# A change to a kernel

A Trainium2 kernel in Tile for eight cores. Each change is traced through the code before it is run; then its result is given, and at the end why.

## The inputs

From the reference program:

~~~python
kernel_name = 'mk_hybrid_d1_jaxref_r8_0e3858'
~~~

The reference program's inputs, by name, type and shape, before any split over the cores:

~~~text
L0_attn_a_hidden_states: bfloat16 [4, 1024, 128]
L0_attn_a_Wq: bfloat16 [128, 128]
L0_attn_a_bq: bfloat16 [128]
L0_attn_a_Wk: bfloat16 [128, 128]
L0_attn_a_bk: bfloat16 [128]
L0_attn_a_Wv: bfloat16 [128, 128]
L0_attn_a_bv: bfloat16 [128]
L0_attn_a_Wo: bfloat16 [128, 128]
L0_attn_a_bo: bfloat16 [128]
L0_attn_b_Wq: bfloat16 [128, 128]
L0_attn_b_bq: bfloat16 [128]
L0_attn_b_Wk: bfloat16 [128, 128]
L0_attn_b_bk: bfloat16 [128]
L0_attn_b_Wv: bfloat16 [128, 128]
L0_attn_b_bv: bfloat16 [128]
L0_attn_b_Wo: bfloat16 [128, 128]
L0_attn_b_bo: bfloat16 [128]
L0_ffn_gate_w: bfloat16 [32, 128]
L0_ffn_gate_bias: bfloat16 [32]
L0_ffn_expert_gate: bfloat16 [32, 64, 128]
L0_ffn_expert_up: bfloat16 [32, 64, 128]
L0_ffn_expert_down: bfloat16 [32, 128, 64]
L0_ffn_shared_gate: bfloat16 [128, 128]
L0_ffn_shared_up: bfloat16 [128, 128]
L0_ffn_shared_down: bfloat16 [128, 128]
~~~

## The kernel

This version passes the check below.

~~~python
from contextlib import ExitStack
import numpy as np
import ml_dtypes
import concourse.bass as bass
import concourse.tile as tile
from concourse import mybir
from concourse.libnrt import (
    PhysicalAddress,
    get_dma_mask_from_physical,
    logical_to_physical_core_id,
)
from concourse.kernels.custom_comms.operand import DstId, remote_transfer
F32 = mybir.dt.float32
F32R = mybir.dt.float32r
BF16 = mybir.dt.bfloat16
F16 = mybir.dt.float16
I32 = mybir.dt.int32
ACT = mybir.ActivationFunctionType
ALU = mybir.AluOpType
AX = mybir.AxisListType
NC = 8
S, E = 1024, 128
OWN = 512
LH, RH = 25, 9
NK = LH + OWN + RH
QB = 86
NB = 6
SCALE = 8.0 ** -0.5
NEG = -1e30
def input_shard_spec():
    return {"L0_attn_a_hidden_states": (("core_a", "core_b"), None, None)}
def _block(b):
    nq = min(QB, OWN - QB * b)
    return nq, nq + LH + RH
def _mask_table():
    m = np.zeros((2, QB, NB, 128), np.float32)
    for hf in range(2):
        for b in range(NB):
            nq, nk = _block(b)
            i = hf * OWN + QB * b + np.arange(nq)[:, None]
            j = hf * OWN + QB * b - LH + np.arange(nk)[None, :]
            cs = i // 10 * 10
            ce = np.minimum(cs + 10, S)
            ok = ((j >= cs) & (j < ce)) | ((j >= i - 25) & (j < cs))
            ok &= (j >= 0) & (j < S)
            m[hf, :nq, b, :nk] = np.where(ok, 0.0, NEG)
    return m.reshape(2, QB, NB * 128).astype(ml_dtypes.bfloat16)
def _const_f32():
    c = np.zeros((128, 132), np.float32)
    c[:, :128] = np.eye(128)
    for j in range(4):
        c[:, 128 + j] = (np.arange(128) // 8) % 4 == j
    return c
def _selector():
    m = np.zeros((32, 16, 128), np.float16)
    for pr in range(16):
        m[2 * pr, pr, 0:64] = 1
        m[2 * pr + 1, pr, 64:128] = 1
    return m.reshape(32, 16 * 128)
def kernel(tc, ins, outs):
    nc = tc.nc
    out = outs[0]
    g = lambda k: ins["L0_" + k]
    V, A, P, T = nc.vector, nc.scalar, nc.gpsimd, nc.tensor
    pid = nc.partition_id()
    hf = pid % 2
    x_in = g("attn_a_hidden_states")
    mask_d = nc.inline_tensor(_mask_table(), name="mask_tab")
    sel_d = nc.inline_tensor(_selector(), name="selector")
    cf_d = nc.inline_tensor(_const_f32(), name="const_f32")
    with (
        nc.allow_low_precision(reason="fp16/bf16 operands with fp32 accumulation"),
        nc.allow_non_contiguous_dma(reason="small bias loads"),
        tc.tile_pool(name="const", bufs=1) as cp,
        tc.tile_pool(name="work", bufs=2) as wp,
        tc.tile_pool(name="big", bufs=1) as bp,
        tc.tile_pool(name="rot3", bufs=3) as rp,
        tc.tile_pool(name="epool", bufs=5) as ep,
        tc.tile_pool(name="dram", bufs=2, space=bass.MemoryType.DRAM) as dp,
        tc.tile_pool(name="ps_s", bufs=3, space=bass.MemoryType.PSUM) as pss,
        tc.tile_pool(name="ps_m", bufs=1, space=bass.MemoryType.PSUM) as psm,
        tc.tile_pool(name="ps_a", bufs=1, space=bass.MemoryType.PSUM) as psa,
        ExitStack() as ctx,
    ):
        xs = bp.tile([128, OWN], F16, name="xs")
        xr = bp.tile([128, OWN], F16, name="xr")
        gas = [bp.tile([128, 8, 2, E], BF16, name=f"ga{hx}") for hx in range(2)]
        ctx.enter_context(tc.manual_schedule())
        xo = cp.tile([128, 4, E], BF16, name="xo")
        nc.sync.dma_start(
            out=xo[:].rearrange("p (h t) e -> p h (t e)", h=2),
            in_=x_in[0, bass.ds(hf * OWN, OWN), :].rearrange("(h p t) e -> p h (t e)", h=2, t=2))
        xh = cp.tile([LH + RH, E], BF16, name="xh")
        cf = cp.tile([128, 132], F32, name="cf")
        nc.scalar.dma_start(out=cf[:], in_=cf_d[:, :])
        nc.scalar.dma_start(out=xh[:], in_=x_in[0, OWN - LH:OWN + RH, :])
        ident = cf[:, 0:128]
        hms = cf[:, 128:132]
        nhalf = cp.tile([128, 8], F32, name="nhalf")
        V.memset(nhalf[:], -0.5)
        idb = cp.tile([128, 128], BF16, name="idb")
        wT, wn = {}, {}
        small = ("attn_a_Wk", "attn_a_Wv", "attn_a_Wq", "attn_a_Wo",
                 "ffn_gate_w", "ffn_shared_gate", "ffn_shared_up", "ffn_shared_down",
                 "attn_b_Wq", "attn_b_Wk", "attn_b_Wv", "attn_b_Wo")
        def load_w(eng, k):
            w = cp.tile([g(k).shape[0], 128], BF16, name=k + "_n")
            eng.dma_start(out=w[:], in_=g(k)[:, :])
            wn[k] = w
        load_w(nc.gpsimd, small[0])
        load_w(nc.scalar, small[1])
        load_w(nc.gpsimd, small[2])
        mk = cp.tile([QB, NB, 128], BF16, name="mk")
        nc.scalar.dma_start(
            out=mk[:],
            in_=mask_d[bass.ds(hf, 1), :, :].rearrange("o q (b k) -> (o q) b k", b=NB))
        bcol_b = cp.tile([128, 4], BF16, name="bcol_b")
        bcols = ("attn_a_bq", "attn_a_bv", "attn_b_bq", "attn_b_bk")
        nc.sync.dma_start(out=bcol_b[:, 0:1], in_=g(bcols[0])[:].unsqueeze(1))
        brow = cp.tile([128, 3, 128], BF16, name="brow")
        brows = ("attn_a_bo", "attn_b_bo", "attn_b_bv")
        dperm = dp.tile([16, 128, 2, 64], BF16, name="dperm")
        for s in range(2):
            nc.sync.dma_start(
                out=dperm[:, :, s], in_=g("ffn_expert_down").rearrange("(e s) h i -> s e h i", s=2)[s])
        egT = cp.tile([128, 16, 128], BF16, name="egT")
        nc.sync.dma_start_transpose(
            egT[:].rearrange("p e i -> p (e i)"), g("ffn_expert_gate").rearrange("e i h -> (e i) h"))
        euT = cp.tile([128, 16, 128], BF16, name="euT")
        nc.sync.dma_start_transpose(
            euT[:].rearrange("p e i -> p (e i)"), g("ffn_expert_up").rearrange("e i h -> (e i) h"))
        edT = cp.tile([128, 16, 128], BF16, name="edT")
        nc.sync.dma_start_transpose(
            edT[:].rearrange("p e h -> p (e h)"), dperm[:].rearrange("e h s i -> (e h) (s i)"))
        gb_b = cp.tile([128, 32], BF16, name="gb_b")
        sel = cp.tile([32, 16, 128], F16, name="sel_w")
        def late_loads():
            load_w(nc.gpsimd, small[3])
            nc.gpsimd.dma_start(out=bcol_b[:, 1:2], in_=g(bcols[1])[:].unsqueeze(1))
            nc.gpsimd.dma_start(out=brow[:, 0], in_=g(brows[0])[:].unsqueeze(0).to_broadcast([128, 128]))
            for k in small[4:]:
                load_w(nc.gpsimd, k)
            for i, k in list(enumerate(brows))[1:]:
                nc.gpsimd.dma_start(out=brow[:, i], in_=g(k)[:].unsqueeze(0).to_broadcast([128, 128]))
            nc.gpsimd.dma_start(out=gb_b[:], in_=g("ffn_gate_bias")[:].unsqueeze(0).to_broadcast([128, 32]))
            nc.gpsimd.dma_start(out=sel[:].rearrange("e p k -> e (p k)"), in_=sel_d[:, :])
            for i in range(2, 4):
                nc.gpsimd.dma_start(out=bcol_b[:, i:i + 1], in_=g(bcols[i])[:].unsqueeze(1))
        def transpose_w(keys, dts):
            ps = psm.tile([128, 512], F32, name="m")
            pb = ps[:].bitcast(BF16)
            for i, k in enumerate(keys):
                n = g(k).shape[0]
                T.transpose(pb[:, 128 * i:128 * i + n], wn[k][:], idb[:n, :n])
            for i, (k, dt) in enumerate(zip(keys, dts)):
                n = g(k).shape[0]
                w = cp.tile([128, n], dt, name=k)
                V.tensor_copy(w[:], pb[:, 128 * i:128 * i + n])
                wT[k] = w
        def ln_stats(src, n, t):
            st = wp.tile([128, 4, 6], F32, name="ln_st")
            mv = wp.tile([128, 4, 2], F32, name="ln_mv", bufs=4)
            for i in range(t):
                V.bn_stats(st[:n, i], src[:n, i])
            for i in range(t):
                V.bn_aggr(mv[:n, i], st[:n, i])
            rr = wp.tile([128, 4], F32, name="ln_rr", bufs=4)
            P.tensor_scalar(rr[:n, :t], mv[:n, :t, 1], 1e-5, 1.0, ALU.add, ALU.mult)
            P.tensor_tensor(rr[:n, :t], rr[:n, :t], nhalf[:n, :t], ALU.pow)
            return mv, rr
        def ln_apply(dst, src, n, t, mvrr):
            mv, rr = mvrr
            for i in range(t):
                V.tensor_scalar(dst[:n, i], src[:n, i], mv[:n, i, 0:1], rr[:n, i:i + 1],
                                ALU.subtract, ALU.mult)
        def small_ps():
            return psm.tile([128, 512], F32, name="m")
        def slot_ps():
            return pss.tile([128, 2, 512], F32, name="s")[:, 0]
        def moe_pre(xin, hx, bank=small_ps):
            src = xin[:, 2 * hx:2 * hx + 2]
            st = ln_stats(src, 128, 2)
            yield
            xl = wp.tile([128, 2, E], F32, name="xl_m")
            ln_apply(xl, src, 128, 2, st)
            ps = bank()
            for t in range(2):
                T.transpose(ps[:, 128 * t:128 * t + 128], xl[:, t], ident)
            xT32 = wp.tile([128, 256], F32, name="xT32")
            V.tensor_copy(xT32[:], ps[:, 0:256])
            xT16 = wp.tile([128, 256], F16, name="xT16")
            A.copy(xT16[:], ps[:, 0:256])
            yield xT16
            pl = bank()
            for t in range(2):
                T.matmul(pl[:, 32 * t:32 * t + 32], lhsT=xT32[:, 128 * t:128 * t + 128], rhs=gw[:],
                         start=True, stop=True, skip_group_check=True)
            th = wp.tile([128, 2, 32], F32, name="th")
            A.activation(th[:].rearrange("p t e -> p (t e)"), pl[:, 0:64], ACT.Tanh, scale=0.5)
            yield
            ch = wp.tile([128, 2, 32], F32, name="ch")
            V.scalar_tensor_tensor(out=ch[:], in0=th[:], scalar=0.5,
                                   in1=gbh[:].unsqueeze(1).to_broadcast([128, 2, 32]), op0=ALU.mult, op1=ALU.add)
            sco = wp.tile([128, 2, 32], F32, name="sco")
            P.tensor_scalar(sco[:], th[:], 0.5, 0.5, ALU.mult, ALU.add)
            mx = wp.tile([128, 2, 4, 8], F32, name="mx")
            for t in range(2):
                for gr in range(4):
                    V.max(mx[:, t, gr], ch[:, t, 8 * gr:8 * gr + 8])
            gs = wp.tile([128, 2, 8], F32, name="gs")
            V.memset(gs[:], -3e38)
            yield
            V.tensor_tensor(gs[:, :, 0:4].unsqueeze(3), mx[:, :, :, 0:1], mx[:, :, :, 1:2], ALU.add)
            gm = wp.tile([128, 2, 8], F32, name="gm")
            for t in range(2):
                V.max(gm[:, t], gs[:, t])
            gsel = wp.tile([128, 2, 4], F32, name="gsel")
            V.tensor_tensor(gsel[:], gs[:, :, 0:4], gm[:, :, 1:2].to_broadcast([128, 2, 4]), ALU.is_ge)
            mkd = wp.tile([128, 2, 32], F32, name="mkd")
            V.tensor_tensor(mkd[:].rearrange("p t (g e) -> p (t g) e", g=4),
                            ch[:].rearrange("p t (g e) -> p (t g) e", g=4),
                            gsel[:].rearrange("p t g -> p (t g)").unsqueeze(2).to_broadcast([128, 8, 8]),
                            ALU.mult)
            m8 = wp.tile([128, 2, 8], F32, name="m8")
            rep = wp.tile([128, 2, 32], F32, name="rep")
            for t in range(2):
                V.max(m8[:, t], mkd[:, t])
            for t in range(2):
                V.match_replace(rep[:, t], m8[:, t], mkd[:, t], -1e30)
            wk = wp.tile([128, 2, 32], F32, name="wk")
            sm = wp.tile([128, 2], F32, name="sm")
            for t in range(2):
                V.scalar_tensor_tensor(out=wk[:, t], in0=rep[:, t], scalar=-1e29, in1=sco[:, t],
                                       op0=ALU.is_lt, op1=ALU.mult, accum_out=sm[:, t:t + 1])
            V.tensor_scalar(sm[:], sm[:], 1e-20, 0.4, ALU.add, ALU.mult)
            V.reciprocal(sm[:], sm[:])
            for t in range(2):
                V.tensor_scalar(wk[:, t], wk[:, t], sm[:, t:t + 1], None, ALU.mult)
            yield
            pw = bank()
            for t in range(2):
                T.transpose(pw[0:32, 128 * t:128 * t + 128], wk[:, t], ident)
            wTs = wp.tile([32, 256], F16, name="wTs")
            V.tensor_copy(wTs[:], pw[0:32, 0:256])
            yield src, xT16, wTs
        def last(gen):
            for r in gen:
                pass
            return r
        def moe_hidden():
            return (wp.tile([128, 17, 256], F16, name="H"), wp.tile([128, 16, 256], F16, name="wB"))
        def w_dma(wTs, wB):
            wd = dp.tile([32, 256], F16, name="wd")
            nc.sync.dma_start(out=wd[:], in_=wTs[:])
            for s in range(2):
                nc.sync.dma_start(
                    out=wB[64 * s:64 * s + 64],
                    in_=wd[:].rearrange("(e s) t -> s e t", s=2)[s].unsqueeze(0).to_broadcast([64, 16, 256]))
        def w_pe(wTs, wB, k):
            sc = pss.tile([128, 2, 512], F32, name="s")
            for i in range(4):
                T.matmul(sc[:, i // 2, 256 * (i % 2):256 * (i % 2) + 256], lhsT=sel[:, 4 * k + i], rhs=wTs[:],
                         start=True, stop=True, skip_group_check=True)
            A.copy(wB[:, 4 * k:4 * k + 4].rearrange("p a b -> p (a b)"), sc[:].rearrange("p a b -> p (a b)"))
        def slot_mm(xT16, pp, evac):
            sc = pss.tile([128, 2, 512], F32, name="s")
            n = 2 if pp < 8 else 1
            for kk, (we, ws) in enumerate(((egT, sgT), (euT, suT))):
                for i in range(n):
                    lhsT = we[:, 2 * pp + i] if pp < 8 else ws[:]
                    T.matmul(sc[:, kk, 256 * i:256 * i + 256], lhsT=lhsT, rhs=xT16[:],
                             start=True, stop=True, skip_group_check=True)
            a = wp.tile([128, 512], F16, name="silu", bufs=6)
            A.activation(a[:, 0:256 * n], sc[:, 0, 0:256 * n], ACT.Silu)
            up = sc[:, 1, 0:256 * n]
            if evac:
                ub = wp.tile([128, 512], F16, name="up", bufs=6)
                A.copy(ub[:, 0:256 * n], up)
                up = ub[:, 0:256 * n]
            return a[:, 0:256 * n], up
        def slot_hu(H, pp, au):
            hp = H[:, 2 * pp:2 * pp + au[0].shape[1] // 256].rearrange("p a b -> p (a b)")
            V.tensor_tensor(hp, *au, ALU.mult)
        def moe_mul(eng, H, wB, pp):
            hp = H[:, 2 * pp:2 * pp + 2].rearrange("p a b -> p (a b)")
            eng.tensor_tensor(hp, hp, wB[:, 2 * pp:2 * pp + 2].rearrange("p a b -> p (a b)"), ALU.mult)
        def moe_down(H, acc, prs):
            for pr in prs:
                for t in range(2):
                    T.matmul(acc[:, 128 * t:128 * t + 128], lhsT=H[:, pr, 128 * t:128 * t + 128],
                             rhs=(edT[:, pr] if pr < 16 else sdT[:]),
                             start=(pr == 16 and t == 0), stop=(pr == 15), skip_group_check=True)
        def moe_out(dst, acc, src):
            V.tensor_tensor(dst[:].rearrange("p t e -> p (t e)"), acc[:, 0:256],
                            src.rearrange("p t e -> p (t e)"), ALU.add)
        def step(gen, n=1):
            for _ in range(n):
                r = next(gen, None)
            return r
        xlh = bp.tile([128, 1, E], F32, name="xl_h")
        xl = bp.tile([128, 4, E], F32, name="xl_a")
        st = ln_stats(xo, 128, 4)
        sth = ln_stats(xh[:].unsqueeze(1), LH + RH, 1)
        late_loads()
        V.tensor_copy(idb[:], ident)
        bcol = cp.tile([128, 4], F32, name="bcol")
        bqs = cp.tile([128, 1], F32, name="bqs")
        gbh = cp.tile([128, 32], F32, name="gbh")
        V.tensor_copy(bcol[:, 0:1], bcol_b[:, 0:1])
        transpose_w(small[0:3], [F32] * 3)
        ln_apply(xl, xo, 128, 4, st)
        ln_apply(xlh, xh[:].unsqueeze(1), LH + RH, 1, sth)
        xT = bp.tile([128, NK], F32, name="xT_a")
        pt = pss.tile([128, 2, 512], F32, name="s")
        for t in range(4):
            T.transpose(pt[:, 0, 128 * t:128 * t + 128], xl[:, t], ident)
        T.transpose(pt[:, 1, 0:LH + RH], xlh[:LH + RH, 0], ident[:LH + RH, :LH + RH])
        V.tensor_copy(xT[:, LH:LH + OWN].rearrange("f (h p t) -> f h t p", h=2, t=2),
                      pt[:, 0].rearrange("f (h t p) -> f h t p", h=2, t=2))
        A.copy(xT[:, 0:LH], pt[:, 1, 0:LH])
        A.copy(xT[:, LH + OWN:], pt[:, 1, LH:LH + RH])
        kT = bp.tile([128, NK], F32, name="kT_a")
        pk = pss.tile([128, 2, 512], F32, name="s")
        T.matmul(pk[:, 0], lhsT=wT["attn_a_Wk"][:], rhs=xT[:, 0:512], start=True, stop=True)
        T.matmul(pk[:, 1, 0:NK - 512], lhsT=wT["attn_a_Wk"][:], rhs=xT[:, 512:], start=True, stop=True)
        A.copy(kT[:, 0:512], pk[:, 0])
        A.copy(kT[:, 512:], pk[:, 1, 0:NK - 512])
        qm = bp.tile([128, 4, OWN], F32, name="qm_a")
        pq = pss.tile([128, 2, 512], F32, name="s")
        T.matmul(pq[:, 0], lhsT=wT["attn_a_Wq"][:], rhs=xT[:, LH:LH + OWN], start=True, stop=True)
        q32 = bp.tile([128, OWN], F32, name="q32_a")
        V.tensor_scalar(q32[:], pq[:, 0], bcol[:, 0:1], SCALE, ALU.add, ALU.mult)
        for j in range(4):
            V.tensor_scalar(qm[:, j], q32[:], hms[:, j:j + 1], None, ALU.mult)
        vb = bp.tile([128, NB, 16, 10], F32R, name="vb_a")
        on = cp.tile([128, NB, 16, 2], F32, name="ones_a")
        vp = bp.tile([128, 8, 4, 160], F16, name="vp")
        P.memset(vp[:].rearrange("p a b c -> p (a b c)"), 0.0)
        V.memset(on[:].rearrange("p b h d -> p (b h d)"), 1.0)
        V.tensor_copy(vb[:, :, :, 8:10], on[:])
        pv = pss.tile([128, 2, 512], F32, name="s")
        for b in range(NB):
            nq, nk = _block(b)
            T.matmul(pv[:nk, b // 4, 128 * (b % 4):128 * (b % 4) + 128], lhsT=xT[:, QB * b:QB * b + nk],
                     rhs=wT["attn_a_Wv"][:], start=True, stop=True, skip_group_check=True)
        for b0, b1, i in ((0, 4, 0), (4, 5, 1), (5, 6, 1)):
            nk = _block(b0)[1]
            c0 = 128 * (b0 % 4)
            V.tensor_copy(vb[:nk, b0:b1, :, 0:8].rearrange("p b h d -> p (b h) d"),
                          pv[:nk, i, c0:c0 + 128 * (b1 - b0)].rearrange("p (h d) -> p h d", d=8))
        oT = bp.tile([128, OWN], F32, name="oT_a")
        pes, os_ = {}, {}
        def a_qk(b):
            nq, nk = _block(b)
            q0 = QB * b
            pes[b] = wp.tile([128, 4, 4 * QB], F32R, name="pe")
            sc = [pss.tile([128, 2, 512], F32, name="s") for _ in range(2)]
            for j in range(4):
                for gg in range(4):
                    T.matmul(sc[gg // 2][:nk, gg % 2, j * nq:(j + 1) * nq],
                             lhsT=kT[32 * gg:32 * gg + 32, q0:q0 + nk],
                             rhs=qm[32 * gg:32 * gg + 32, j, q0:q0 + nq],
                             start=(j == 0), stop=False, skip_group_check=True)
            for gg in range(4):
                T.matmul(sc[gg // 2][:nk, gg % 2, 0:4 * nq], lhsT=mk[:nq, b, 0:nk],
                         rhs=idb[:nq, 0:nq].unsqueeze(1).to_broadcast([nq, 4, nq]),
                         start=False, stop=True, skip_group_check=True)
            for gp in range(2):
                A.activation(pes[b][:nk, 2 * gp:2 * gp + 2, 0:4 * nq], sc[gp][:nk, :, 0:4 * nq], ACT.Exp)
        def a_pv(b):
            nq, nk = _block(b)
            acc = psa.tile([128, 512], F32, name="a")
            for h in range(16):
                hw = min(16, h + 8)
                T.matmul(acc[:nq, h * 10:hw * 10],
                         lhsT=pes[b][:nk, h // 4, (h % 4) * nq:(h % 4 + 1) * nq],
                         rhs=vb[:nk, b, h:hw, :].rearrange("p h d -> p (h d)"),
                         start=True, stop=True, skip_group_check=True)
            av = acc[:nq, 0:160].rearrange("p (h d) -> p h d", d=10)
            rc = wp.tile([128, 16, 1], F32, name="rc")
            V.reciprocal(rc[:nq], av[:, :, 8:9])
            os_[b] = wp.tile([128, 16, 8], F32, name="o_a")
            V.tensor_tensor(os_[b][:nq], av[:, :, 0:8], rc[:nq].to_broadcast([nq, 16, 8]), ALU.mult)
        def a_tr(b):
            nq, nk = _block(b)
            pt = psm.tile([128, 512], F32, name="m")
            T.transpose(pt[:, 0:nq], os_[b][:nq].rearrange("p h d -> p (h d)"), ident[:nq, :nq])
            V.tensor_scalar(oT[:, QB * b:QB * b + nq], pt[:, 0:nq], bcol[:, 1:2], None, ALU.add)
        x1 = bp.tile([128, 4, E], F32, name="x1")
        def a_wo(hx):
            ps = psm.tile([128, 512], F32, name="m")
            for t in range(2):
                lhsT = oT[:].rearrange("f (h p t) -> f h t p", h=2, t=2)[:, hx, t]
                T.matmul(ps[:, 128 * t:128 * t + 128], lhsT=lhsT, rhs=wT["attn_a_Wo"][:],
                         start=True, stop=True, skip_group_check=True)
            V.tensor_tensor(x1[:, 2 * hx:2 * hx + 2].rearrange("p t e -> p (t e)"), ps[:, 0:256],
                            xb[:, 2 * hx:2 * hx + 2].rearrange("p t e -> p (t e)"), ALU.add)
        a_qk(0)
        transpose_w(small[3:4], [F32])
        a_qk(1)
        a_pv(0)
        xb = bp.tile([128, 4, E], F32, name="xb")
        P.tensor_tensor(xb[:], xo[:], brow[:, 0:1].to_broadcast([128, 4, 128]), ALU.add)
        for b in range(2, NB):
            a_qk(b)
            if b == 2:
                V.tensor_copy(bcol[:, 1:4], bcol_b[:, 1:4])
                V.tensor_scalar(bqs[:], bcol[:, 2:3], SCALE, None, ALU.mult)
                V.tensor_scalar(gbh[:], gb_b[:], 0.5, None, ALU.add)
            a_tr(b - 2)
            a_pv(b - 1)
            if b == 3:
                transpose_w(small[4:], [F32] + [BF16] * 6 + [F32])
                sgT, suT, sdT, gw = (wT["ffn_" + k] for k in ("shared_gate", "shared_up", "shared_down", "gate_w"))
            if b == 4:
                a_wo(0)
                p0 = moe_pre(x1, 0)
                step(p0)
        a_tr(NB - 2)
        xT0 = step(p0)
        a_pv(NB - 1)
        step(p0, 2)
        a_tr(NB - 1)
        a_wo(1)
        cc = ctx.enter_context(tc.collective(
            replica_groups=[list(range(NC))], sems=3, shared_outs=[xr[:], gas[0][:], gas[1][:]]))
        x2 = bp.tile([128, 4, E], F32, name="x2")
        x2b = bp.tile([128, 4, E], F32, name="x2b")
        qb = bp.tile([128, 4, OWN], F16, name="qm_b")
        kb = bp.tile([128, 2, OWN], F16, name="kT_b")
        def b_v(si, t0, n, ps):
            V.tensor_tensor(
                vp[:, 4 * si + t0:4 * si + t0 + n].rearrange("p t g (j c) -> p t (g j) c", c=40)[:, :, :, 0:8],
                ps.rearrange("p (t h d) -> p t h d", t=n, d=8),
                brow[:, 2].rearrange("p (h d) -> p h d", d=8).unsqueeze(1).to_broadcast([128, n, 16, 8]), ALU.add)
        def b_own(hx):
            c = slice(256 * hx, 256 * hx + 256)
            P.tensor_tensor(x2b[:, 2 * hx:2 * hx + 2], x2[:, 2 * hx:2 * hx + 2],
                            brow[:, 1:2].to_broadcast([128, 2, 128]), ALU.add)
            st = ln_stats(x2[:, 2 * hx:2 * hx + 2], 128, 2)
            yield
            xl = wp.tile([128, 2, E], F32, name="xl_m")
            ln_apply(xl, x2[:, 2 * hx:2 * hx + 2], 128, 2, st)
            ps = psm.tile([128, 512], F32, name="m")
            for t in range(2):
                T.transpose(ps[:, 128 * t:128 * t + 128], xl[:, t], ident)
            V.tensor_copy(xs[:, c], ps[:, 0:256])
            yield
            ps = pss.tile([128, 2, 512], F32, name="s")
            T.matmul(ps[:, 0, 0:256], lhsT=wT["attn_b_Wq"][:], rhs=xs[:, c], start=True, stop=True, skip_group_check=True)
            T.matmul(ps[:, 1, 0:256], lhsT=wT["attn_b_Wk"][:], rhs=xs[:, c], start=True, stop=True, skip_group_check=True)
            for t in range(2):
                T.matmul(ps[:, 0, 256 + 128 * t:384 + 128 * t], lhsT=xs[:, c][:, 128 * t:128 * t + 128],
                         rhs=wT["attn_b_Wv"][:], start=True, stop=True, skip_group_check=True)
            q16 = wp.tile([128, 256], F16, name="q16")
            A.activation(q16[:], ps[:, 0, 0:256], ACT.Identity, bias=bqs[:], scale=SCALE)
            A.activation(kb[:, 0, c], ps[:, 1, 0:256], ACT.Identity, bias=bcol[:, 3:4])
            for j in range(4):
                V.tensor_scalar(qb[:, j, c], q16[:], hms[:, j:j + 1], None, ALU.mult)
            b_v(0, 2 * hx, 2, ps[:, 0, 256:512])
            yield
        def moe_first(p0, p1, xT0):
            h0, h1 = moe_hidden(), moe_hidden()
            m0, m1 = {}, {}
            def a0(*pps):
                for pp in pps:
                    m0[pp] = slot_mm(xT0, pp, pp in (0, 1, 2, 3, 4, 5))
            def b0(*pps):
                for pp in pps:
                    slot_hu(h0[0], pp, m0[pp])
            step(p1)
            a0(8, 0)
            step(p0)
            a0(1)
            xT1 = step(p1)
            b0(8, 0)
            a0(2)
            step(p1)
            w_dma(step(p0)[2], h0[1])
            b0(1)
            a0(3, 4)
            step(p1)
            a0(5)
            step(p1)
            b0(2, 3)
            wTs1 = step(p1)[2]
            a0(6)
            b0(4, 5)
            a0(7)
            b0(6)
            m1[8] = slot_mm(xT1, 8, False)
            b0(7)
            for i in range(8):
                m1[i] = slot_mm(xT1, i, False)
                slot_hu(h1[0], (8, *range(8))[i], m1[(8, *range(8))[i]])
                moe_mul(P if i % 2 == 0 else V, *h0, i)
                if i in (1, 2, 3, 4):
                    w_pe(wTs1, h1[1], i - 1)
                if i >= 4:
                    moe_mul(P if i in (5, 6) else V, *h1, i - 4)
            slot_hu(h1[0], 7, m1[7])
            for i in range(4, 8):
                moe_mul(P if i == 4 else V, *h1, i)
            return h0, h1
        def moe_end(h, src, dst):
            acc = psa.tile([128, 512], F32, name="a")
            moe_down(h[0], acc, (16, *range(16)))
            moe_out(dst, acc, src)
        h0, h1 = moe_first(p0, moe_pre(x1, 1), xT0)
        moe_end(h0, x1[:, 0:2], x2[:, 0:2])
        o0, o1 = b_own(0), b_own(1)
        step(o0)
        moe_end(h1, x1[:, 2:4], x2[:, 2:4])
        step(o1)
        step(o0, 2)
        def send():
            for arm in tc.SwitchCoreId([mybir.EngineType.Pool], n=256):
                dst = logical_to_physical_core_id(arm.logical ^ 1, arm.node_id_4, trn_type="TRN2")
                pa = PhysicalAddress.from_phys(dst)
                mask = get_dma_mask_from_physical(arm.pa.phys, dst)
                cc.remote_dma_fused([remote_transfer(
                    dst_ids=[DstId(rid=pa.rid, pnc=pa.pnc)], dma_engine_mask=mask,
                    remote_sem=cc.sems[0].sem, src=xs[:], dst=xr[:])])
                cc.wait_inc(cc.sems[0], bin(mask).count("1"), acquire=[xr[:]])
        def kv_partner():
            ps = pss.tile([128, 2, 512], F32, name="s")
            T.matmul(ps[:, 0], lhsT=wT["attn_b_Wk"][:], rhs=xr[:], start=True, stop=True)
            for t in range(4):
                T.matmul(ps[:, 1, 128 * t:128 * t + 128], lhsT=xr[:, 128 * t:128 * t + 128],
                         rhs=wT["attn_b_Wv"][:], start=True, stop=True, skip_group_check=True)
            A.activation(kb[:, 1], ps[:, 0], ACT.Identity, bias=bcol[:, 3:4])
            b_v(1, 0, 4, ps[:, 1])
        units = [(qh, kt) for qh in range(2) for kt in range(8)]
        NU = len(units)
        es, ss, dns, pns, oaccs = {}, {}, {}, {}, {}
        x3 = bp.tile([128, 4, E], F32, name="x3")
        def qk(m):
            qh, kt = units[m // 2]
            p, si, t = m % 2, kt // 4, kt % 4
            if p == 0:
                es[m // 2] = ep.tile([128, 2, 2, 2, 2, 256], BF16, name="e")
            sc = [pss.tile([128, 2, 512], F32, name="s") for _ in range(2)]
            for jx in range(2):
                for gg in range(4):
                    T.matmul(sc[gg // 2][:, gg % 2, 256 * jx:256 * jx + 256],
                             lhsT=kb[32 * gg:32 * gg + 32, si, 128 * t:128 * t + 128],
                             rhs=qb[32 * gg:32 * gg + 32, 2 * p + jx, 256 * qh:256 * qh + 256],
                             start=True, stop=True, skip_group_check=True)
            for gp in range(2):
                A.activation(es[m // 2][:, p, gp].rearrange("p i j q -> p i (j q)"), sc[gp][:], ACT.Exp)
        def den(m):
            n, p = m // 2, m % 2
            if p == 0:
                dns[n] = psm.tile([128, 512], F32, name="m")
            for i in range(8):
                gp, gi, jx = i // 4, i // 2 % 2, i % 2
                T.matmul(dns[n][:, 0:256], lhsT=idb[:], rhs=es[n][:, p, gp, gi, jx],
                         start=(p == 0 and i == 0), stop=(p == 1 and i == 7))
            if p == 1:
                rcp = rp.tile([128, 256], BF16, name="rcp")
                dsb = rp.tile([128, 256], F32, name="dsb")
                V.tensor_copy(dsb[:], dns[n][:, 0:256])
                V.reciprocal(rcp[:], dsb[:])
                pns[n] = es[n][:].bitcast(F16)
                for u in range(4):
                    dst = pns[n][:, u // 2, u % 2].rearrange("p i j q -> p (i j) q")
                    src = es[n][:, u // 2, u % 2].rearrange("p i j q -> p (i j) q")
                    for eng, lo, hi in {2: ((V, 0, 2), (P, 2, 4)), 3: ((P, 0, 4),)}.get(u, ((V, 0, 4),)):
                        eng.tensor_tensor(dst[:, lo:hi], src[:, lo:hi],
                                          rcp[:].unsqueeze(1).to_broadcast([128, hi - lo, 256]), ALU.mult)
        def pv(n):
            qh, kt = units[n]
            if kt == 0:
                oaccs[qh] = psa.tile([128, 512], F32, name="a")
            for j in range(4):
                for gg in range(4):
                    T.matmul(oaccs[qh][32 * gg:32 * gg + 32, 0:256],
                             lhsT=vp[:, kt, gg, 32 * j:32 * j + 32], rhs=pns[n][:, j // 2, gg // 2, gg % 2, j % 2],
                             start=(kt == 0 and j == 0), stop=(kt == 7 and j == 3), skip_group_check=True)
            if kt == 7:
                obs[qh] = wp.tile([128, 256], F32, name="ob")
                V.tensor_copy(obs[qh][:], oaccs[qh][:, 0:256])
        obs = {}
        def wo(qh):
            ps = slot_ps()
            for t in range(2):
                T.matmul(ps[:, 128 * t:128 * t + 128], lhsT=obs[qh][:, 128 * t:128 * t + 128],
                         rhs=wT["attn_b_Wo"][:], start=True, stop=True, skip_group_check=True)
            V.tensor_tensor(x3[:, 2 * qh:2 * qh + 2].rearrange("p t e -> p (t e)"), ps[:, 0:256],
                            x2b[:, 2 * qh:2 * qh + 2].rearrange("p t e -> p (t e)"), ALU.add)
        qk(0)
        step(o1)
        for m in range(2 * NU):
            if m == 0:
                step(o1)
                send()
            if m == 7:
                kv_partner()
            if m + 1 < 2 * NU:
                qk(m + 1)
            if m % 2 == 0 and m >= 6:
                pv(m // 2 - 3)
            den(m)
            if m == 21:
                wo(0)
                p0 = moe_pre(x3, 0, slot_ps)
            if m == 25:
                step(p0)
        xT0 = step(p0)
        pv(NU - 3)
        pv(NU - 2)
        step(p0)
        pv(NU - 1)
        step(p0)
        wo(1)
        ov = out.rearrange("b (c h p t) e -> p (b c) h (t e)", c=2, h=2, t=2)
        ys = [bp.tile([128, 2, E], BF16, name=f"y{hx}") for hx in range(2)]
        def gather(hx):
            return cc.remote_dma_broadcast_einops(gas[hx][:], ys[hx][:], remote_sem=cc.sems[1 + hx],
                                                  repeat="R p t e -> S p R t e")
        def store(hx, inc):
            cc.wait_inc(cc.sems[1 + hx], inc, acquire=[gas[hx][:]])
            nc.sync.dma_start(out=ov[:, :, hx], in_=gas[hx][:].rearrange("p r t e -> p r (t e)"))
        h0, h1 = moe_first(p0, moe_pre(x3, 1, slot_ps), xT0)
        moe_end(h0, x3[:, 0:2], ys[0])
        i0 = gather(0)
        moe_end(h1, x3[:, 2:4], ys[1])
        i1 = gather(1)
        store(0, i0)
        store(1, i1)
~~~

## The check

Each version is built for the chip and then run in the instruction-level simulator with its race detector on. The run must end, and the outputs must be finite and agree with the reference within bounds. A version can fail by a data race, a semaphore race, a deadlock, NaN or inf, wrong values, a read of memory that it has not written, or a refusal by the build. The simulator fills memory that was never written with NaN and refuses most reads of bytes that still belong to an earlier tile. Tile gives a tile its slot at its first write; tiles of one tag take their slots in the order in which the code first writes them, while other ready work may be reordered; a deadlock over slots is found when the kernel is built.

## Change 1, to the kernel above

~~~diff
--- before.py
+++ after.py
@@ -27,6 +27,7 @@
 NB = 6
 SCALE = 8.0 ** -0.5
 NEG = -1e30
+SAFE = 60.0
 def input_shard_spec():
     return {"L0_attn_a_hidden_states": (("core_a", "core_b"), None, None)}
 def _block(b):
@@ -46,10 +47,11 @@
             m[hf, :nq, b, :nk] = np.where(ok, 0.0, NEG)
     return m.reshape(2, QB, NB * 128).astype(ml_dtypes.bfloat16)
 def _const_f32():
-    c = np.zeros((128, 132), np.float32)
+    c = np.zeros((128, 148), np.float32)
     c[:, :128] = np.eye(128)
     for j in range(4):
         c[:, 128 + j] = (np.arange(128) // 8) % 4 == j
+    c[:, 132:] = np.arange(128)[:, None] // 8 == np.arange(16)
     return c
 def _selector():
     m = np.zeros((32, 16, 128), np.float16)
@@ -91,7 +93,7 @@
             out=xo[:].rearrange("p (h t) e -> p h (t e)", h=2),
             in_=x_in[0, bass.ds(hf * OWN, OWN), :].rearrange("(h p t) e -> p h (t e)", h=2, t=2))
         xh = cp.tile([LH + RH, E], BF16, name="xh")
-        cf = cp.tile([128, 132], F32, name="cf")
+        cf = cp.tile([128, 148], F32, name="cf")
         nc.scalar.dma_start(out=cf[:], in_=cf_d[:, :])
         nc.scalar.dma_start(out=xh[:], in_=x_in[0, OWN - LH:OWN + RH, :])
         ident = cf[:, 0:128]
@@ -99,6 +101,9 @@
         nhalf = cp.tile([128, 8], F32, name="nhalf")
         V.memset(nhalf[:], -0.5)
         idb = cp.tile([128, 128], BF16, name="idb")
+        hblk = cp.tile([128, 16], BF16, name="hblk")
+        ones = cp.tile([128, 1], F32, name="ones")
+        V.memset(ones[:], 1.0)
         wT, wn = {}, {}
         small = ("attn_a_Wk", "attn_a_Wv", "attn_a_Wq", "attn_a_Wo",
                  "ffn_gate_w", "ffn_shared_gate", "ffn_shared_up", "ffn_shared_down",
@@ -173,6 +178,31 @@
             for i in range(t):
                 V.tensor_scalar(dst[:n, i], src[:n, i], mv[:n, i, 0:1], rr[:n, i:i + 1],
                                 ALU.subtract, ALU.mult)
+        def safe_heads(sq_q, sq_k, bank):
+            nq, n = len(sq_q), len(sq_q) + len(sq_k)
+            ps = bank()
+            for i, sq in enumerate((*sq_q, *sq_k)):
+                T.matmul(ps[:, 16 * i:16 * i + 16], lhsT=sq, rhs=hblk[:], start=True, stop=True, skip_group_check=True)
+            mx = wp.tile([128, 2, 16], F32, name="sh_mx")
+            for i, (lo, hi) in enumerate(((0, nq), (nq, n))):
+                V.tensor_reduce(mx[:, i], ps[:, 16 * lo:16 * hi].rearrange("p (t h) -> p h t", h=16),
+                                axis=AX.X, op=ALU.max)
+            yield
+            ps = bank()
+            for i in range(2):
+                T.transpose(ps[0:16, 128 * i:128 * i + 128], mx[:, i], ident)
+            m2 = wp.tile([16, 2], F32, name="sh_m2")
+            V.tensor_reduce(m2[:], ps[0:16, 0:256].rearrange("h (a t) -> h a t", a=2), axis=AX.X, op=ALU.max)
+            ok = wp.tile([16, 1], F32, name="sh_ok")
+            V.tensor_scalar(ok[:], m2[:, 0:1], m2[:, 1:2], SAFE * SAFE, ALU.mult, ALU.is_le)
+            yield
+            ps = bank()
+            T.matmul(ps[0:1, 0:1], lhsT=ok[:], rhs=ones[0:16], start=True, stop=True)
+            cnt = wp.tile([1, 1], I32, name="sh_cnt")
+            V.tensor_copy(cnt[:], ps[0:1, 0:1])
+            yield cnt
+        def unsafe(cnt):
+            return nc.values_load(cnt[0:1, 0:1], min_val=0, max_val=16) < 16
         def small_ps():
             return psm.tile([128, 512], F32, name="m")
         def slot_ps():
@@ -186,8 +216,8 @@
             ps = bank()
             for t in range(2):
                 T.transpose(ps[:, 128 * t:128 * t + 128], xl[:, t], ident)
-            xT32 = wp.tile([128, 256], F32, name="xT32")
-            V.tensor_copy(xT32[:], ps[:, 0:256])
+            xT32 = wp.tile([128, 2, 256], F32, name="xT32")[:, 0]
+            V.tensor_copy(xT32, ps[:, 0:256])
             xT16 = wp.tile([128, 256], F16, name="xT16")
             A.copy(xT16[:], ps[:, 0:256])
             yield xT16
@@ -303,6 +333,7 @@
         sth = ln_stats(xh[:].unsqueeze(1), LH + RH, 1)
         late_loads()
         V.tensor_copy(idb[:], ident)
+        V.tensor_copy(hblk[:], cf[:, 132:148])
         bcol = cp.tile([128, 4], F32, name="bcol")
         bqs = cp.tile([128, 1], F32, name="bqs")
         gbh = cp.tile([128, 32], F32, name="gbh")
@@ -325,13 +356,17 @@
         T.matmul(pk[:, 1, 0:NK - 512], lhsT=wT["attn_a_Wk"][:], rhs=xT[:, 512:], start=True, stop=True)
         A.copy(kT[:, 0:512], pk[:, 0])
         A.copy(kT[:, 512:], pk[:, 1, 0:NK - 512])
+        sqk = wp.tile([128, NK], BF16, name="sq_b", bufs=3)
+        A.activation(sqk[:], kT[:], ACT.Square)
         qm = bp.tile([128, 4, OWN], F32, name="qm_a")
         pq = pss.tile([128, 2, 512], F32, name="s")
         T.matmul(pq[:, 0], lhsT=wT["attn_a_Wq"][:], rhs=xT[:, LH:LH + OWN], start=True, stop=True)
-        q32 = bp.tile([128, OWN], F32, name="q32_a")
-        V.tensor_scalar(q32[:], pq[:, 0], bcol[:, 0:1], SCALE, ALU.add, ALU.mult)
+        q32 = bp.tile([128, 4, E], F32, name="x3")[:].rearrange("p t e -> p (t e)")
+        V.tensor_scalar(q32, pq[:, 0], bcol[:, 0:1], SCALE, ALU.add, ALU.mult)
         for j in range(4):
-            V.tensor_scalar(qm[:, j], q32[:], hms[:, j:j + 1], None, ALU.mult)
+            V.tensor_scalar(qm[:, j], q32, hms[:, j:j + 1], None, ALU.mult)
+        sqq = wp.tile([128, NK], BF16, name="sq_b", bufs=3)
+        A.activation(sqq[:, 0:OWN], q32, ACT.Square)
         vb = bp.tile([128, NB, 16, 10], F32R, name="vb_a")
         on = cp.tile([128, NB, 16, 2], F32, name="ones_a")
         vp = bp.tile([128, 8, 4, 160], F16, name="vp")
@@ -379,13 +414,45 @@
             av = acc[:nq, 0:160].rearrange("p (h d) -> p h d", d=10)
             rc = wp.tile([128, 16, 1], F32, name="rc")
             V.reciprocal(rc[:nq], av[:, :, 8:9])
-            os_[b] = wp.tile([128, 16, 8], F32, name="o_a")
+            if b not in os_:
+                os_[b] = wp.tile([128, 16, 8], F32, name="o_a")
             V.tensor_tensor(os_[b][:nq], av[:, :, 0:8], rc[:nq].to_broadcast([nq, 16, 8]), ALU.mult)
         def a_tr(b):
             nq, nk = _block(b)
             pt = psm.tile([128, 512], F32, name="m")
             T.transpose(pt[:, 0:nq], os_[b][:nq].rearrange("p h d -> p (h d)"), ident[:nq, :nq])
             V.tensor_scalar(oT[:, QB * b:QB * b + nq], pt[:, 0:nq], bcol[:, 1:2], None, ALU.add)
+        def a_exact(blocks):
+            for b in blocks:
+                nq, nk = _block(b)
+                q0 = QB * b
+                pes[b] = wp.tile([128, 17, 256], F16, name="H")[:].rearrange("k a b -> k (a b)").bitcast(F32R)
+                pes[b] = pes[b][:, 0:16 * QB].rearrange("k (g q) -> k g q", g=4)
+                os_[b] = wp.tile([128, 2, E], F32, name="xl_m")[:, 0].rearrange("p (h d) -> p h d", d=8)
+                for gp in range(2):
+                    sc = pss.tile([128, 2, 512], F32, name="s")
+                    for i in range(2):
+                        r = 32 * (2 * gp + i)
+                        for j in range(4):
+                            T.matmul(sc[:nq, i, 128 * j:128 * j + nk], lhsT=qm[r:r + 32, j, q0:q0 + nq],
+                                     rhs=kT[r:r + 32, q0:q0 + nk], start=(j == 0), stop=False, skip_group_check=True)
+                    for i in range(2):
+                        T.matmul(sc[:nq, i].rearrange("q (j k) -> q j k", j=4)[:, :, 0:nk], lhsT=idb[:nq, 0:nq],
+                                 rhs=mk[:nq, b, 0:nk].unsqueeze(1).to_broadcast([nq, 4, nk]),
+                                 start=False, stop=True, skip_group_check=True)
+                    sv = sc[:nq].rearrange("q i (j k) -> q (i j) k", j=4)[:, :, 0:nk]
+                    mx = wp.tile([128, 8], F32, name="ax_mx")
+                    V.tensor_reduce(mx[:nq], sv, axis=AX.X, op=ALU.max)
+                    pq = wp.tile([128, 16, 256], F16, name="wB")[:, 0:8].bitcast(F32)
+                    V.tensor_tensor(pq[:nq, :, 0:nk], sv, mx[:nq].unsqueeze(2).to_broadcast([nq, 8, nk]), ALU.subtract)
+                    A.activation(pq[:nq, :, 0:nk], pq[:nq, :, 0:nk], ACT.Exp)
+                    for i in range(2):
+                        pt = psm.tile([128, 512], F32, name="m")
+                        for j in range(4):
+                            T.transpose(pt[:nk, j * nq:(j + 1) * nq], pq[:nq, 4 * i + j, 0:nk], ident[:nq, :nq])
+                        V.tensor_copy(pes[b][:nk, 2 * gp + i, 0:4 * nq], pt[:nk, 0:4 * nq])
+                a_pv(b)
+                a_tr(b)
         x1 = bp.tile([128, 4, E], F32, name="x1")
         def a_wo(hx):
             ps = psm.tile([128, 512], F32, name="m")
@@ -398,6 +465,9 @@
         a_qk(0)
         transpose_w(small[3:4], [F32])
         a_qk(1)
+        sh = safe_heads([sqq[:, 128 * i:128 * i + 128] for i in range(4)],
+                        [sqk[:, c:c + 128] for c in (0, 128, 256, 384, NK - 128)], small_ps)
+        step(sh)
         a_pv(0)
         xb = bp.tile([128, 4, E], F32, name="xb")
         P.tensor_tensor(xb[:], xo[:], brow[:, 0:1].to_broadcast([128, 4, 128]), ALU.add)
@@ -412,7 +482,11 @@
             if b == 3:
                 transpose_w(small[4:], [F32] + [BF16] * 6 + [F32])
                 sgT, suT, sdT, gw = (wT["ffn_" + k] for k in ("shared_gate", "shared_up", "shared_down", "gate_w"))
+            if b in (2, 3):
+                cnt = step(sh)
             if b == 4:
+                with tc.If(unsafe(cnt)):
+                    a_exact((0, 1, 2))
                 a_wo(0)
                 p0 = moe_pre(x1, 0)
                 step(p0)
@@ -421,6 +495,8 @@
         a_pv(NB - 1)
         step(p0, 2)
         a_tr(NB - 1)
+        with tc.If(unsafe(cnt)):
+            a_exact((3, 4, 5))
         a_wo(1)
         cc = ctx.enter_context(tc.collective(
             replica_groups=[list(range(NC))], sems=3, shared_outs=[xr[:], gas[0][:], gas[1][:]]))
@@ -428,6 +504,7 @@
         x2b = bp.tile([128, 4, E], F32, name="x2b")
         qb = bp.tile([128, 4, OWN], F16, name="qm_b")
         kb = bp.tile([128, 2, OWN], F16, name="kT_b")
+        qs16 = bp.tile([128, OWN], F16, name="qs_b")
         def b_v(si, t0, n, ps):
             V.tensor_tensor(
                 vp[:, 4 * si + t0:4 * si + t0 + n].rearrange("p t g (j c) -> p t (g j) c", c=40)[:, :, :, 0:8],
@@ -452,11 +529,11 @@
             for t in range(2):
                 T.matmul(ps[:, 0, 256 + 128 * t:384 + 128 * t], lhsT=xs[:, c][:, 128 * t:128 * t + 128],
                          rhs=wT["attn_b_Wv"][:], start=True, stop=True, skip_group_check=True)
-            q16 = wp.tile([128, 256], F16, name="q16")
-            A.activation(q16[:], ps[:, 0, 0:256], ACT.Identity, bias=bqs[:], scale=SCALE)
+            q16 = qs16[:, c]
+            A.activation(q16, ps[:, 0, 0:256], ACT.Identity, bias=bqs[:], scale=SCALE)
             A.activation(kb[:, 0, c], ps[:, 1, 0:256], ACT.Identity, bias=bcol[:, 3:4])
             for j in range(4):
-                V.tensor_scalar(qb[:, j, c], q16[:], hms[:, j:j + 1], None, ALU.mult)
+                V.tensor_scalar(qb[:, j, c], q16, hms[:, j:j + 1], None, ALU.mult)
             b_v(0, 2 * hx, 2, ps[:, 0, 256:512])
             yield
         def moe_first(p0, p1, xT0):
@@ -534,11 +611,8 @@
         NU = len(units)
         es, ss, dns, pns, oaccs = {}, {}, {}, {}, {}
         x3 = bp.tile([128, 4, E], F32, name="x3")
-        def qk(m):
-            qh, kt = units[m // 2]
-            p, si, t = m % 2, kt // 4, kt % 4
-            if p == 0:
-                es[m // 2] = ep.tile([128, 2, 2, 2, 2, 256], BF16, name="e")
+        def b_scores(qh, kt, p):
+            si, t = kt // 4, kt % 4
             sc = [pss.tile([128, 2, 512], F32, name="s") for _ in range(2)]
             for jx in range(2):
                 for gg in range(4):
@@ -546,6 +620,44 @@
                              lhsT=kb[32 * gg:32 * gg + 32, si, 128 * t:128 * t + 128],
                              rhs=qb[32 * gg:32 * gg + 32, 2 * p + jx, 256 * qh:256 * qh + 256],
                              start=True, stop=True, skip_group_check=True)
+            return sc
+        def b_pv(acc, pn, kt):
+            for j in range(4):
+                for gg in range(4):
+                    T.matmul(acc[32 * gg:32 * gg + 32, 0:256],
+                             lhsT=vp[:, kt, gg, 32 * j:32 * j + 32], rhs=pn[:, j // 2, gg // 2, gg % 2, j % 2],
+                             start=(kt == 0 and j == 0), stop=(kt == 7 and j == 3), skip_group_check=True)
+        def b_exact(qh):
+            acc = psa.tile([128, 512], F32, name="a")
+            for kt in range(8):
+                mx = wp.tile([128, 2, 256], F32, name="xT32")
+                sa = []
+                for p in range(2):
+                    sc = b_scores(qh, kt, p)
+                    sv = wp.tile([128, 17, 256], F16, name="H")[:, 0:16].bitcast(F32)
+                    sv = sv.rearrange("k a b -> k (a b)").rearrange("k (h q) -> k h q", q=256)
+                    for gp in range(2):
+                        A.copy(sv[:, 4 * gp:4 * gp + 4], sc[gp][:].rearrange("k i (j q) -> k (i j) q", j=2))
+                    V.tensor_reduce(mx[:, p], sv.rearrange("k h q -> k q h"), axis=AX.X, op=ALU.max)
+                    sa.append(sv)
+                V.tensor_tensor(mx[:, 0], mx[:, 0], mx[:, 1], ALU.max)
+                e = wp.tile([128, 16, 256], F16, name="wB")[:].bitcast(BF16)
+                for p in range(2):
+                    V.tensor_tensor(sa[p], sa[p], mx[:, 0:1].to_broadcast([128, 8, 256]), ALU.subtract)
+                    A.activation(e[:, 8 * p:8 * p + 8], sa[p], ACT.Exp)
+                V.tensor_reduce(mx[:, 0], e.rearrange("k h q -> k q h"), axis=AX.X, op=ALU.add)
+                rcp = rp.tile([128, 256], BF16, name="rcp")
+                V.reciprocal(rcp[:], mx[:, 0])
+                pn = e.bitcast(F16)
+                V.tensor_tensor(pn, e, rcp[:].unsqueeze(1).to_broadcast([128, 16, 256]), ALU.mult)
+                b_pv(acc, pn.rearrange("k (a b c d) q -> k a b c d q", a=2, b=2, c=2), kt)
+            V.tensor_copy(obs[qh][:], acc[:, 0:256])
+        def qk(m):
+            qh, kt = units[m // 2]
+            p = m % 2
+            if p == 0:
+                es[m // 2] = ep.tile([128, 2, 2, 2, 2, 256], BF16, name="e")
+            sc = b_scores(qh, kt, p)
             for gp in range(2):
                 A.activation(es[m // 2][:, p, gp].rearrange("p i j q -> p i (j q)"), sc[gp][:], ACT.Exp)
         def den(m):
@@ -572,11 +684,7 @@
             qh, kt = units[n]
             if kt == 0:
                 oaccs[qh] = psa.tile([128, 512], F32, name="a")
-            for j in range(4):
-                for gg in range(4):
-                    T.matmul(oaccs[qh][32 * gg:32 * gg + 32, 0:256],
-                             lhsT=vp[:, kt, gg, 32 * j:32 * j + 32], rhs=pns[n][:, j // 2, gg // 2, gg % 2, j % 2],
-                             start=(kt == 0 and j == 0), stop=(kt == 7 and j == 3), skip_group_check=True)
+            b_pv(oaccs[qh], pns[n], kt)
             if kt == 7:
                 obs[qh] = wp.tile([128, 256], F32, name="ob")
                 V.tensor_copy(obs[qh][:], oaccs[qh][:, 0:256])
@@ -601,7 +709,19 @@
             if m % 2 == 0 and m >= 6:
                 pv(m // 2 - 3)
             den(m)
+            if m == 9:
+                sqs = []
+                for src in (kb[:, 0], kb[:, 1], qs16[:]):
+                    sq = wp.tile([128, NK], BF16, name="sq_b", bufs=3)
+                    P.tensor_tensor(sq[:, 0:OWN], src, src, ALU.mult)
+                    sqs.append([sq[:, 128 * i:128 * i + 128] for i in range(4)])
+            if m == 13:
+                sh = safe_heads(sqs[2], sqs[0] + sqs[1], slot_ps)
+            if m in (13, 15, 17):
+                cnt = step(sh)
             if m == 21:
+                with tc.If(unsafe(cnt)):
+                    b_exact(0)
                 wo(0)
                 p0 = moe_pre(x3, 0, slot_ps)
             if m == 25:
@@ -612,6 +732,8 @@
         step(p0)
         pv(NU - 1)
         step(p0)
+        with tc.If(unsafe(cnt)):
+            b_exact(1)
         wo(1)
         ov = out.rearrange("b (c h p t) e -> p (b c) h (t e)", c=2, h=2, t=2)
         ys = [bp.tile([128, 2, E], BF16, name=f"y{hx}") for hx in range(2)]
~~~

### Trace

1. The diff in order.
 - `SAFE`; `_const_f32` and `cf` grow to 148 columns, the last 16 being a head-block indicator.
 - New const tiles `hblk` and `ones`; new `safe_heads` and `unsafe`.
 - `xT32` becomes `[128, 2, 256]`, with slice 0 used.
 - `sqk` and `sqq` are squares in tag `sq_b` (3 slots). `q32` moves to bp tag `x3`.
 - `a_pv` keeps an existing `os_[b]`. `a_exact` uses tags `H`, `wB`, `xl_m`, `ax_mx`, `s`, `m`, `a`, `rc`.
 - Three generator steps produce `cnt`; two `tc.If` blocks in layer a.
 - `qs_b` replaces `q16`. `b_scores` and `b_pv` are factored out.
 - `b_exact` uses `xT32`, `H`, `wB`, `rcp`, `s`, `a`. Squares are taken at m == 9, steps run at 13/15/17, and Ifs stand at m == 21 and before `wo(1)`.

2. Space, in padded bytes per partition.
 - const: xo 1024, xh 256, cf 608, nhalf 32, idb 256, hblk 32, ones 32, twelve `_n` 3072, mk 1536, bcol_b 32, brow 768, three expert tiles 12288, gb_b 64, sel 4096, bcol/bqs/gbh 192, transposed weights 2048+128+1536+512, on 768. Sum 29280.
 - big: xs/xr 2048, gas 8192, xl_h 512, xl_a 2048, xT_a and kT_a 4416, qm_a 8192, x3 2048, vb 3840, vp 10240, oT/x1/xb/x2/x2b 10240, qm_b 4096, kT_b 2048, qs_b 1024, ys 1024. Sum 59968.
 - work: LN tiles 448, xl_m 2048, xT32 4096, xT16 1024, gate tiles 4096, wTs 1024, H 17408, wB 16384, silu and up 12288, pe 11008, rc/o_a/ob 3200, sq_b 3×1120 = 3360, sh_* and ax_mx 512. Sum 76896.
 - rot3 4608, epool 5×8192 = 40960.
 - Total 211712. The SBUF page of the Trainium skill gives 224 − 16, about 208 KiB usable. It fits with about 1,100 left. PSUM stays at 3×2+1+1 = 8 banks.

3. Can `x3` serve twice with bufs=1? The first tile is read by four `tensor_scalar(qm[:, j], q32, ...)` and by `A.activation(sqq[:, 0:OWN], q32, ACT.Square)`. The second is first written in `wo(0)` at m == 21. All readers of the first come long before, so the slot is free.

4. Inputs of `safe_heads` in layer a. `sqk` covers all 546 columns; both `A.copy(kT...)` calls fill 0:512 and 512:546. The slices start at 0, 128, 256, 384 and 418, and the last ends at 546. `sqq` is read up to 512, which is what is written. `hblk` is filled by `V.tensor_copy(hblk[:], cf[:, 132:148])` before use. Columns used are 9×16 = 144, inside one bank. All 128 partitions of `mx` are written by reduces of `[128, 16, t]`. Each bank is a single-shot write with start=True on disjoint columns, and nothing accumulates, so the cleared bits do no harm.

5. Generator counts. The first `step(sh)` stands before `a_pv(0)`; b = 2 gives the transpose, max and `ok`; b = 3 yields `cnt`. The If at b == 4 therefore has a tile. In layer b, m = 13, 15 and 17 give yields 1, 2 and 3, and `cnt` is real at 21. Tag `sh_cnt` has two slots and no later writer replaces either value before its use. The third stage multiplies `[16,1]` by `[16,1]` and converts 0..16 exactly to int32, within `max_val=16`.

6. `a_exact` shapes. `H` is 17×256 fp16, which is 2176 four-byte words; 0:1376 is taken as 4×344. For b = 0, nq = 86 and nk = 120, so 4·nq = 344 fits. For b = 5, nq = 82 and nk = 116. `pq` is `wB[:, 0:8]` as 8×128 fp32, and nk ≤ 120 fits. `sv` reads only columns 128j..128j+nk, all written by the four score matmuls. `start=(j == 0)` clears the bank once, later j overwrite their clear columns, then the mask matmul adds over `[nq, 4, nk]`, 480 columns at most. Each bank i has one row group r for scores.

7. Could the mask matmul, on 86 rows, meet the score matmuls of another row tile in its bank? It follows them on TensorE and uses rows 0–85, while the scores use r..r+31. For r = 96 (gp = 1, i = 1) the groups 0–2 and 3 seem disjoint. K = 86 exceeds 64, so its tile spans the full array, and the Trainium skill reserves row-tile collisions for tiles of one tiling mode. The same score-then-mask pair exists in `a_qk`. No new pairing arises.

8. Operands. `V.tensor_tensor(pq..., sv, mx...)` has one PSUM input. Transposes are fp32 into fp32 PSUM, and the copy writes the F32R view that `a_pv` reads. Order `2 * gp + i` and j matches `h // 4`, `h % 4`. Each row's maximum is subtracted before the Exp, so the denominator is at least 1.

9. `os_` handling. On the normal path `if b not in os_` allocates `o_a`. In the exact path `os_[b]` is an `xl_m` view shaped `[128,16,8]`. Afterwards nothing outside the If reads `os_[0..2]`, because `a_tr(2)` precedes it at b = 4. Blocks 0–2 write oT 0..257, and `a_wo(0)` needs 0..255. Blocks 3–5 precede `a_wo(1)`. `os_[3]` stays in its `o_a` slot until `a_tr(3)`.

10. Slots held across the layer-a Ifs. At b == 4 no `m` or `a` tile is open: `a_pv(3)` and `a_tr(2)` are evacuated. At the second, p0 has done `Tanh` and finished its `xl_m`; outside the Ifs `H` and `wB` are first taken by `moe_first` later. Nothing waits on a tile released after the If.

11. Layer-b squares. `kb[:, 1]` is written by `kv_partner()` at m == 7 and squared at m == 9. Both halves of `qs16` are written by `step(o0, 2)` and by o1's last step at m == 0. GpSimd touches SBUF only. Three `sq_b` tiles need three slots, and the layer-a ones were released at their matmuls. `slot_ps` frees within each step; the `m` bank, possibly held by `den`, is not used.

12. `b_exact(0)` at m == 21. `pv(7)` ran at m = 20, so `obs[0]` exists and bank `a` is evacuated; `pv(8)` opens it at m = 22. `den(21)` is p = 1, so its bank is closed. Per kt, `sa` holds two `H` tiles, exactly two slots; for its `H` slots the next kt waits for the Exps. `e` uses one of two `wB` slots. Are any `H` slots still held by the first MoE? `moe_end(h1...)` came before. Trip kt = 0, p = 0: `sc` takes two of three `s` slots, freed by A.copy.

13. Head order: sv index 4gp+2i+j, e index 8p+that; the rearrange `(a b c d)` gives p, gp, i, j, as `b_pv` indexes. `b_exact(1)` follows `pv(NU - 1)`, when `obs[1]` is written and `xT32` of p0 has been read by the gate matmul; its second slot is also free.

14. Registers: `values_load` and a Tile If inside `manual_schedule` with the collective open are not printed in their internals; the printed use supplies a written int32 tile and a bounded value.

15. Weighing: no missing writer, bad count or slot cycle was found. The riskiest access is `b_exact` reusing `a`, `H` and `wB` at m == 21, closed by `pv(8)` opening only at m == 22 and by `moe_end(h1, ...)` before. The remaining risks are the margin of about 1,100 bytes and the builder's treatment of the Ifs. The forecast is a pass.

Verdict before the run: it passes the check (chance of passing: 74 in 100).

### Result

The version passed the check.

## Why change 1 passed

A near version deadlocked:

~~~text
concourse.bass_interp.DeadlockException: Deadlock detected!
Tile e_2935 (needed by I-2903, BassTileConditionalBlock from kernel.py::725) is waiting for a slot of tag 'e' (without tag= or offset=, a tile's tag is its name) of pool 'epool' (bufs=5); only 4 of that tag's slots are held (by e_2645, e_2719, e_2790, e_2859), but this control-flow block can't start until as many are free as its body uses.
If the tiles on a line above must be live at the same time, raise bufs= for their tag or give some of them another tag.
Core 0, ins I-3347, InstMatmult from kernel.py::697 deadlocked waiting for instruction I-3345, InstTensorCopy from kernel.py::656 to complete in instruction I-3347
[cut]
~~~

From that version to this one:

~~~diff
--- before.py
+++ after.py
@@ -642,16 +642,14 @@
                     sa.append(sv)
                 V.tensor_tensor(mx[:, 0], mx[:, 0], mx[:, 1], ALU.max)
-                e = ep.tile([128, 2, 2, 2, 2, 256], BF16, name="e")
+                e = wp.tile([128, 16, 256], F16, name="wB")[:].bitcast(BF16)
                 for p in range(2):
                     V.tensor_tensor(sa[p], sa[p], mx[:, 0:1].to_broadcast([128, 8, 256]), ALU.subtract)
-                    A.activation(e[:, p].rearrange("k b c d q -> k (b c d) q"), sa[p], ACT.Exp)
-                ev = e[:].rearrange("k a b c d q -> k (a b c d) q")
-                V.tensor_reduce(mx[:, 0], ev.rearrange("k h q -> k q h"), axis=AX.X, op=ALU.add)
+                    A.activation(e[:, 8 * p:8 * p + 8], sa[p], ACT.Exp)
+                V.tensor_reduce(mx[:, 0], e.rearrange("k h q -> k q h"), axis=AX.X, op=ALU.add)
                 rcp = rp.tile([128, 256], BF16, name="rcp")
                 V.reciprocal(rcp[:], mx[:, 0])
-                pn = e[:].bitcast(F16)
-                V.tensor_tensor(pn.rearrange("k a b c d q -> k (a b c d) q"), ev,
-                                rcp[:].unsqueeze(1).to_broadcast([128, 16, 256]), ALU.mult)
-                b_pv(acc, pn, kt)
+                pn = e.bitcast(F16)
+                V.tensor_tensor(pn, e, rcp[:].unsqueeze(1).to_broadcast([128, 16, 256]), ALU.mult)
+                b_pv(acc, pn.rearrange("k (a b c d) q -> k a b c d q", a=2, b=2, c=2), kt)
             V.tensor_copy(obs[qh][:], acc[:, 0:256])
         def qk(m):
~~~

The easiest place to break was slot use inside `with tc.If(unsafe(cnt)):` around `b_exact(0)` at m == 21. The rule comes from the message: a control-flow block "can't start until as many are free as its body uses". In the near version the body took `ep.tile(..., name="e")`, once per kt trip.

At that point `pv(7)` ran at m = 20 and `qk(22)` has already been written. Units 8, 9, 10 and 11 therefore hold four of the five `e` slots, and only `pv(8)` at m == 22, after the block, starts releasing them. One slot was free, the body needed more, and the block, the copy and the matmul behind it waited for ever. The copy is likely the one into `obs[qh]` and the matmul the one in `wo(0)`.

This version writes `e = wp.tile([128, 16, 256], F16, name="wB")[:].bitcast(BF16)`. No `wB` or `H` tile is live there: the first MoE has ended and the second has not begun. `xT32`, `s`, `rcp` and `a` have only readers issued before the block. The same holds before `wo(1)`. In `a_exact`, `pes[b]` uses `H` for the same need, because `pes[4]` still holds a `pe` slot at b == 4. `if b not in os_` keeps `o_a` out of the block while `os_[3]` is live.

On a chip. No chip run of this version is shown, and a pass in the simulator leaves that open.

The trace in hindsight. Step 12 decided it, with step 10: both ask which slots are live around the Ifs. Neither states that a block needs its body's slots free before it starts. Step 12 checks `a`, `H`, `wB` and the first `s` trip, but gives no account of `rcp`, and never counts the four `e` tiles that make the choice of `wB` matter.

Step 7 is false in "reserves row-tile collisions for tiles of one tiling mode". The PSUM page reports a measurement for one mode and quotes a general ban on different row tiles in one bank, so mixed modes stay open.

Step 2 recounts to 211712, with about 1,100 bytes left. Step 14 rested on unseen builder behaviour. The pass settles the space and both builder doubts. Whether the run took any of the four exact arms is not shown.

To carry over. When a Tile `If` is added in the middle of a software pipeline, list every tag its body allocates and count the slots still held by tiles whose last reader is written after the block. The block needs its body's slots free before it starts.
